# Two attention layers with routed experts over a batch of eight

A Trainium2 kernel in raw Bass, and a series of changes to it. Each change is traced through the code, then its result is given.

For each of `BATCH` = 8 sequences of 512 rows the kernel computes two attention layers, each with a mixture of eight experts, in one trip of a loop that every engine runs. TensorE does the matrix products and transposes into PSUM, ScalarE copies and takes exponentials, VectorE reduces, normalises and routes, GpSimd computes norm scales, and SP issues the DMAs. Seven PSUM banks are dealt out in advance by `bank_plan`, and each `claim` on TensorE waits for the release of the job that had the bank before; the eighth bank, `ysum`, accumulates the layer's output. The second attention runs as a software pipeline over `SLOTS` slots, in which TensorE, ScalarE and VectorE do their share of each slot in program order, and work for the next sequence is placed among them. Semaphores with per-trip counts (`PER`, `START`) order all of it.

## The inputs

The reference program's inputs, by name, type and shape:

~~~text
L0_attn_x: float32 [8, 512, 128]
L0_attn_gamma: float32 [128]
L0_attn_w_qkv: float32 [128, 3072]
L0_attn_w_out: float32 [1024, 128]
L0_attn_pm_k: float32 [16, 16, 64]
L0_attn_pm_v: float32 [16, 16, 64]
L0_ffn_Wg: float32 [8, 128, 128]
L0_ffn_Wu: float32 [8, 128, 128]
L0_ffn_Wd: float32 [8, 128, 128]
L0_ffn_Wr: float32 [128, 8]
L0_ffn_temperature: float32 [1]
L1_attn_w_qkv: float32 [128, 384]
L1_attn_w_out: float32 [128, 128]
L1_ffn_Wg: float32 [128, 8]
L1_ffn_bg: float32 [8]
L1_ffn_W1: float32 [8, 128, 128]
L1_ffn_b1: float32 [8, 128]
L1_ffn_W2: float32 [8, 128, 128]
L1_ffn_b2: float32 [8, 128]
~~~

## The kernel

This version passes the check below. Parts that the changes do not touch are left out, as marked.

~~~python
from contextlib import ExitStack
import math
import numpy as np
import concourse.bass as bass
from concourse import mybir
F32 = mybir.dt.float32
F32R = mybir.dt.float32r
BF16 = mybir.dt.bfloat16
F16 = mybir.dt.float16
ALU = mybir.AluOpType
ACT = mybir.ActivationFunctionType
AX = mybir.AxisListType.X
P = 128
BATCH = 8
S = 512
NT = S // P
H = 16
DH0 = 64
DH1 = P // H
SEG = 64
PM = 16
HH = H // 2
CH = HH // 2
NE = 8
GH = 4
NG = H // GH
VW = 32
NB = 7
MASKED = -1e30
CENTER = 1.0 / math.e
LOWER = 0.5 - math.log(4.0 / 3.0)
LOGIT_LOWER = math.log(LOWER / (1.0 - LOWER))
MROW = 96
TERMS = 6
Q_TERMS = ((0, 0, 3), (1, 3, 2), (2, 5, 1))
K_TERMS = ((1, 5), (2, 3), (3, 0))
def key_widths():
    return [S - P * i for i in range(NT)]
# ... lines 39 to 44 left out
MAX_JOBS = sized_jobs([P * (i + 1) for i in range(NT)], range(NT))
EXP_JOBS = sized_jobs(key_widths(), range(NT))
NMJ, NEJ = len(MAX_JOBS), len(EXP_JOBS)
TILE_ENDS = [max(n for n, job in enumerate(EXP_JOBS) if job[0] == i) for i in range(NT)]
PER = {
# ... lines 50 to 61 left out
    "parts_loaded0": 64, "parts_loaded1": 32, "parts_loaded2": 32, "v1_filled": 2, "v1_made": 1, "v1_copied": 1, "rough1_made": NMJ * NG, "max1": NMJ * NG,
    "max1_parts": 3 * NG, "maxT1_made": NG, "maxT1_copied": NG, "max1_stored0": 8 * NG, "max1_stored1": 8 * NG, "max1_rows0": 8 * NG, "max1_rows1": 8 * NG,
    "scores1_made": NEJ * NG, "probs1_made": NEJ * NG, "probs1_masked": NEJ * NG,
    "values1_made": NT * NG, "pv1_copied": NG, "o1_turned": NG, "o1_ready": 2 * NG, "ocT_made": 1, "ocT_copied": 1,
    "out1_added": 1, "hidden_made": 8, "gelu_made": 8, "down1_added": 8, "y1_copied": 1, "y1_turned": 1,
    "out_ready": 1, "stored": 16,
}
N1 = NMJ * NG
S_LAG = 18
V_LAG = S_LAG + 2
SLOTS = N1 + V_LAG + 3
RING = 8
LOADED = 3
TURN_X, TURN_Z = 14, 16
ROUTE_AT = 40
MAX_TURN = 2
EXPERT_AT = {2: 6, 5: 7}
def maxima_slot(g):
    return NMJ * g + NMJ - 1
def values_slot(g):
    return NMJ * g + NMJ - 1 + V_LAG
def bank_plan():
    jobs = []
    def expert(e):
        return [(("wb", e), "glu_c", e + 1), (("gate", e), "glu_a", e + 1), (("up", e), "glu_b", e + 1)]
    def q_jobs(a, heads, ahead):
        return [(("q", a, h), "q_copied", HH * a + h + 1 + ahead * PER["q_copied"]) for h in heads]
    def v_jobs(a, tiles, ahead):
        return [(("v", a, t), "v_copied", NT * a + t + 1 + ahead * PER["v_copied"]) for t in tiles]
    def rough_jobs(a, ahead):
        return [(("rough_pm", a), "max0", 9 * a + 1 + ahead * PER["max0"])] + \
               [(("rough", a, t), "max0", 9 * a + 2 + t + ahead * PER["max0"]) for t in range(NT)]
    def pv_jobs(a, c):
        return [(("pv", a, c), "oT_made", CH * a + c + 1), (("spread", a, c), "spread_copied", CH * a + c + 1)]
# ... lines 96 to 111 left out
    jobs += [("y0", "x1_ready", 1)]
    jobs += q_jobs(0, range(Q_FIRST, HH), 1)
    jobs += [("x1T", "x1T_copied", 1), ("z1", "route1", 1), ("v1", "v1_copied", 1), ("pick", "route1", 7)]
    jobs += [(("rope", j), "rope", (1, 2, 8, 9)[j]) for j in range(4)]
    jobs += [(("hidden", e), "gelu_made", e + 1) for e in range(NE) if e not in EXPERT_AT.values()]
    jobs += rough_jobs(0, 1)
    for slot in range(SLOTS):
        if slot < N1:
            jobs += [(("rough1", slot), "max1", slot + 1)]
        if 0 <= slot - S_LAG < N1:
            jobs += [(("scores1", slot - S_LAG), "probs1_made", slot - S_LAG + 1)]
        if 0 <= slot - V_LAG < N1 and (slot - V_LAG) % NEJ == TILE_ENDS[0]:
            jobs += [(("pv1", (slot - V_LAG) // NEJ), "pv1_copied", (slot - V_LAG) // NEJ + 1)]
        jobs += [(("hidden", EXPERT_AT[slot]), "gelu_made", EXPERT_AT[slot] + 1)] if slot in EXPERT_AT else []
        jobs += [("xT", "xT_copied", 1 + PER["xT_copied"])] if slot == TURN_X else []
        jobs += [("z", "route0", 1 + PER["route0"])] if slot == TURN_Z else []
        for g in range(NG):
            jobs += [(("maxT1", g), "maxT1_copied", g + 1)] if slot == maxima_slot(g) + MAX_TURN else []
            jobs += [(("o1", g), "o1_ready", 2 * g + 2)] if slot == values_slot(g) + 1 else []
    jobs += [(("maxT", 0), "maxT_copied", 1 + PER["maxT_copied"])]
    jobs += v_jobs(0, range(2), 1) + [("ocT", "ocT_copied", 1)] + v_jobs(0, range(2, NT), 1)
    jobs += [("wT", "wT_copied", 1 + PER["wT_copied"]), ("y1", "out_ready", 1)]
    plan, age, last, held = {}, list(range(NB)), {}, set()
    for job, sem, count in jobs:
        bank = next(k for k in age if k not in held)
        if job[0] == "pv1":
            held.add(bank)
        if job[0] == "o1":
            held.discard(plan["pv1", job[1]][0])
        age.remove(bank)
        age.append(bank)
        plan[job] = (bank, last.get(bank))
        last[bank] = (sem, count)
    for job, (bank, before) in plan.items():
        if before is None:
            plan[job] = (bank, (last[bank][0], last[bank][1] - PER[last[bank][0]]))
    return plan
Q_FIRST = 3
PLAN = bank_plan()
START = {"x1_ready": 1, "stored": 1, "y1_turned": 1, "y1_copied": 1}
START.update({sem: PER[sem] for bank, (sem, count) in PLAN.values() if count <= 0})
def build(nc, ins, out):
    plan = PLAN
    with ExitStack() as ctx:
        def sb(name, shape, dt):
            return ctx.enter_context(nc.sbuf_tensor(name, shape, dt))
        sem = {name: ctx.enter_context(nc.semaphore(name)) for name in PER}
        s_load = ctx.enter_context(nc.semaphore("weights_loaded"))
        s_set = ctx.enter_context(nc.semaphore("weights_prepared"))
        s_setpe = ctx.enter_context(nc.semaphore("folded_weights_made"))
        s_clear = ctx.enter_context(nc.semaphore("buffers_cleared"))
        banks = ctx.enter_context(nc.psum_tensor("banks", [P, 8, 512], F32))
        ysum = banks[:, NB, :]
        def bank(job):
            return banks[:, plan[job][0], :]
# ... lines 167 to 198 left out
        QS = sb("QS", [P, LOADED, GH, S], BF16)
        KS = sb("KS", [P, LOADED, GH, S], BF16)
# ... lines 201 to 205 left out
        PT = big[:, 8192:12288].rearrange("p (t h q) -> p t h q", t=NT, h=HH)
# ... lines 207 to 250 left out
        scratch = nc.dram_tensor("scratch", [2, TERMS, P, S], BF16, kind="Internal").ap()
        mrows0 = nc.dram_tensor("mrows0", [2, 2, HH, S], BF16, kind="Internal").ap()
        mrows1 = nc.dram_tensor("mrows1", [NG, 2, GH, S], BF16, kind="Internal").ap()
# ... lines 254 to 266 left out
        def _(sp):
            for name in staged:
                sp.dma_start(place[name], ins[name]).then_inc(s_load, 16)
            for name, t in direct.items():
                dst = t if name == "small" else t[tuple([slice(None)] * len(t.shape))]
                src = ins[name]
                if len(dst.shape) == 3:
                    src = src.rearrange("p (a b) -> p a b", a=dst.shape[1])
                sp.dma_start(dst, src).then_inc(s_load, 16)
            for name, n in START.items():
                sp.sem_inc(sem[name], n)
            sp.dma_start(xin[:, :, :], x_d[0].rearrange("(t p) d -> p t d", p=P)).then_inc(sem["x_loaded"], 16)
            def rows0(up, a):
                sp.wait_ge(sem["maxT_copied"], up("maxT_copied", a + 1))
                sp.dma_start(mrows0[a].rearrange("j h t -> (j h) t"), mT[:, :]).then_inc(sem["max_stored"], 16)
                sp.wait_ge(sem["max_stored"], up("max_stored", 16 * (a + 1)))
                sp.dma_start(QS8[MROW:MROW + 2, :, :], mrows0[a]).then_inc(sem["max_rows"], 16)
            rows0(lambda name, n: START.get(name, 0) + n, 0)
            with sp.Fori(0, BATCH) as b:
                def up(name, n):
                    return b * PER[name] + START.get(name, 0) + n
                sp.wait_ge(sem["x1_ready"], up("x1_ready", 0))
                sp.dma_start(x[:, :, :], x_d[bass.ds(b, 1), :, :].rearrange("a (t p) d -> p (a t) d", p=P)).then_inc(sem["residual_loaded"], 16)
                sp.wait_ge(sem["xn_ready"], up("xn_ready", NT))
                sp.dma_start(xin[:, :, :], x_d[bass.ds(b + 1, 1), :, :].rearrange("a (t p) d -> p (a t) d", p=P)).then_inc(sem["x_loaded"], 16)
                sp.wait_ge(sem["scores_made"], up("scores_made", NT))
                sp.nop(nofuse=True)
                rows0(up, 1)
                for part, first, n in Q_TERMS:
                    sp.wait_ge(sem["rope"], up("rope", (4, 6, 7)[part]))
                    sp.dma_start(scratch[0, first:first + n].rearrange("m p t -> p m t"),
                                 pq[:, 0, part:part + 1, :].broadcast_to([P, n, S])).then_inc(sem["parts_stored"], 16)
                for parts, first in K_TERMS:
                    sp.wait_ge(sem["rope"], up("rope", 7 + (4, 6, 7)[parts - 1]))
                    sp.dma_start(scratch[1, first:first + parts].rearrange("m p t -> p m t"), pq[:, 1, 0:parts, :]).then_inc(sem["parts_stored"], 16)
                sp.wait_ge(sem["parts_stored"], up("parts_stored", PER["parts_stored"]))
                def load_group(g):
                    for j, dst in enumerate((QS, KS)):
                        sp.dma_start(dst[0:TERMS * DH1, g % LOADED, :, :],
                                     scratch[j].rearrange("m (d h) t -> (m d) h t", h=H)[:, GH * g:GH * (g + 1), :])\
                            .then_inc(sem[f"parts_loaded{g % LOADED}"], 16)
                def rows_group(g):
                    sp.wait_ge(sem["maxT1_copied"], up("maxT1_copied", g + 1))
                    sp.dma_start(mrows1[g].rearrange("j h t -> (j h) t"), mT1[:, g % 2, :]).then_inc(sem[f"max1_stored{g % 2}"], 16)
                    sp.wait_ge(sem[f"max1_stored{g % 2}"], up(f"max1_stored{g % 2}", 16 * (g // 2 + 1)))
                    sp.dma_start(QS[MROW:MROW + 2, g % LOADED, :, :], mrows1[g]).then_inc(sem[f"max1_rows{g % 2}"], 16)
                for g in range(LOADED):
                    load_group(g)
                for g in range(NG):
                    rows_group(g)
                    if g + 2 >= LOADED and g + 2 < NG:
                        sp.wait_ge(sem["scores1_made"], up("scores1_made", NEJ * (g + 3 - LOADED)))
                        load_group(g + 2)
                sp.wait_ge(sem["scores1_made"], up("scores1_made", N1))
                sp.nop(nofuse=True)
                rows0(lambda name, n: up(name, n + PER[name]), 0)
                sp.wait_ge(sem["out_ready"], up("out_ready", 1))
                sp.dma_start(out_d[bass.ds(b, 1), :, :].rearrange("a (t p) d -> p (a t) d", p=P), yout[:, :, :]).then_inc(sem["stored"], 16)
            sp.wait_ge(sem["stored"], BATCH * PER["stored"] + START["stored"])
            sp.wait_ge(sem["max_rows"], BATCH * PER["max_rows"] + START.get("max_rows", 0) + 16)
        @block.tensor
        def _(pe):
            pe.wait_ge(s_load, 16 * loads)
            pe.wait_ge(s_set, SETUP_KEYS)
            for h in range(H):
                r, c = DH0 * (h % 2), h // 2
                rows = slice(r, r + DH0)
                mm = pe.matmul(banks[:, 2 * (h % 2) + c // 4, P * (c % 4):P * (c % 4) + P], place["wqT"][rows, P * c:P * c + P],
                               place["wkT"][rows, P * c:P * c + P], start=True, stop=True)
# ... lines 336 to 341 left out
            mm.then_inc(s_setpe, 1)
            pe.wait_ge(s_set, SETUP_ALL)
            pe.wait_ge(s_clear, CLEARED)
            def three(o, w, m, first=True, last=True):
                pe.matmul(o, w[0], m[0], start=first, stop=False, skip_group_check=True)
                pe.matmul(o, w[1], m[0], start=False, stop=False, skip_group_check=True)
                return pe.matmul(o, w[0], m[1], start=False, stop=last, skip_group_check=True)
            def turn(o, src, wait, dt=F32, rows=P):
                o = o if dt == F32 else o.bitcast(BF16)
                for t in range(NT):
                    wait(t)
                    mm = pe.transpose(o[0:rows, P * t:P * (t + 1)], src(t), (ident if dt == F32 else identb[:, :]))
                return mm
            def turn_h(up, claim):
                turn(claim("hT"), lambda t: hn[:, t, :], lambda t: pe.wait_ge(sem["h_ready"], up("h_ready", t + 1)))\
                    .then_inc(sem["hT_made"], 1)
            def queries(up, claim, a, heads):
                pe.wait_ge(sem["h_splits"], up("h_splits", 2))
                for h in heads:
                    o = claim(("q", a, h))
                    three(o, [w[:, HH * a + h, :] for w in aq], [m[:, :] for m in hTs]).then_inc(sem["q_made"], 1)
            def values0(up, claim, a, tiles):
                for t in tiles:
                    o = claim(("v", a, t))
                    three(o, [m[:, P * t:P * (t + 1)] for m in hTs], [w[:, S * a:S * (a + 1)] for w in wv])\
                        .then_inc(sem["v_made"], 1)
# ... lines 368 to 387 left out
            def turn_maxima0(up, claim, a):
                turn(claim(("maxT", a)), lambda t: mp[:, t, :, :].rearrange("p c h -> p (c h)"),
                     lambda t: pe.wait_ge(sem["max0"], up("max0", 9 * (a + 1))) if t == 0 else None,
                     BF16, rows=2 * HH).then_inc(sem["maxT_made"], 1)
            def turn_x(up, claim):
                turn(claim("xT"), lambda t: xn[:, t, :], lambda t: pe.wait_ge(sem["xn_ready"], up("xn_ready", t + 1)))\
                    .then_inc(sem["xT_made"], 1)
            def route_product(up, claim):
                z = claim("z")
                pe.wait_ge(sem["xT_copied"], up("xT_copied", 1))
                for t in range(NT):
                    mm = pe.matmul(z[:, NE * t:NE * (t + 1)], xT[:, P * t:P * (t + 1)], wr, start=True, stop=True)
                mm.then_inc(sem["z_made"], 1)
            def turn_weights(up, claim):
                turn(claim("wT"), lambda t: wp[:, t, :], lambda t: pe.wait_ge(sem["route0"], up("route0", PER["route0"])) if t == 0 else None,
                     BF16, rows=24).then_inc(sem["wT_made"], 1)
            def up_first(name, n):
                return START.get(name, 0) + n
            freed = {}
            def claim_first(job):
                before = freed.get(plan[job][0])
                if before:
                    pe.wait_ge(sem[before[0]], up_first(*before))
                name = job if isinstance(job, str) else job[0]
                freed[plan[job][0]] = {"rough_pm": ("max0", 1), "maxT": ("maxT_copied", 1),
                                       "rough": ("max0", 2 + job[-1] if name == "rough" else 0), "hT": ("hT_copied", 1), "xT": ("xT_copied", 1), "z": ("route0", 1), "wT": ("wT_copied", 1),
                                       "q": ("q_copied", job[-1] + 1 if name == "q" else 0),
                                       "v": ("v_copied", job[-1] + 1 if name == "v" else 0)}[name]
                return bank(job)
            turn_h(up_first, claim_first)
            queries(up_first, claim_first, 0, range(HH))
            rough0(up_first, claim_first, 0)
            turn_maxima0(up_first, claim_first, 0)
            turn_x(up_first, claim_first)
            route_product(up_first, claim_first)
            values0(up_first, claim_first, 0, range(NT))
            turn_weights(up_first, claim_first)
            for name, n in (("q_copied", HH), ("v_copied", NT), ("maxT_copied", 1), ("xT_copied", 1), ("wT_copied", 1)):
                pe.wait_ge(sem[name], up_first(name, n))
            with pe.Fori(0, BATCH) as b:
                def up(name, n):
                    return b * PER[name] + START.get(name, 0) + n
                def up_next(name, n):
                    return up(name, n + PER[name])
                def claim(job):
                    before = plan[job][1]
                    pe.wait_ge(sem[before[0]], up(*before))
                    return bank(job)
# ... lines 436 to 444 left out
                def down0(e):
                    pe.wait_ge(sem["glu_c"], up("glu_c", e + 1))
                    if e == 0:
                        pe.wait_ge(sem["y1_copied"], up("y1_copied", 0))
                    pe.matmul(ysum, wd[:, e, :], glc[:, e % 2, :], start=(e == 0), stop=(e == NE - 1),
                              skip_group_check=True).then_inc(sem["down0_added"], 1)
# ... lines 451 to 454 left out
                def out0(a, c):
                    pe.wait_ge(sem["oT_made"], up("oT_made", CH * a + c + 1))
                    pe.matmul(ysum, wo0[:, CH * a + c, :], oT[:, c % 2, :], start=False, stop=False,
                              skip_group_check=True).then_inc(sem["out0_added"], 1)
# ... lines 459 to 475 left out
                for a in range(2):
# ... lines 477 to 479 left out
                    pe.matmul(o, gpm[:, P * a:P * (a + 1)], hT[:, :], start=False, stop=True, skip_group_check=True)\
                        .then_inc(sem["pm_scores"], 1)
                    pe.wait_ge(sem["max_rows"], up("max_rows", 16 * (a + 1)))
                    for t in range(NT):
                        o = claim(("scores", a, t))
# ... lines 485 to 521 left out
                    if a == 0:
                        turn_maxima0(up, claim, 1)
                    down0(4 * a + 2)
                    weighted_values0(a, 3)
                    out0(a, 2)
                    expert0(4 * a + 3)
                    out0(a, 3)
                    if a == 0:
                        values0(up, claim, 1, range(NT))
                    if a:
                        queries(up_next, claim, 0, range(Q_FIRST))
                    down0(4 * a + 3)
                turn(claim("y0"), lambda t: yT[:, P * t:P * (t + 1)],
                     lambda t: pe.wait_ge(sem["y0_copied"], up("y0_copied", 1)) if t == 0 else None).then_inc(sem["y0_turned"], 1)
                queries(up_next, claim, 0, range(Q_FIRST, HH))
                turn(claim("x1T"), lambda t: xn1[:, t, :], lambda t: pe.wait_ge(sem["xn1_ready"], up("xn1_ready", t + 1)))\
                    .then_inc(sem["x1T_made"], 1)
                o = claim("z1")
                pe.wait_ge(sem["x1T_copied"], up("x1T_copied", 1))
                for t in range(NT):
                    mm = pe.matmul(o[:, NE * t:NE * (t + 1)], xT[:, P * t:P * (t + 1)], wgate, start=True, stop=True)
                mm.then_inc(sem["z1_made"], 1)
# ... lines 544 to 547 left out
                turn(claim("pick"), lambda t: rt[:, 5, t, :],
                     lambda t: pe.wait_ge(sem["route1"], up("route1", 6)) if t == 0 else None, rows=NE).then_inc(sem["pick_turned"], 1)
                pe.wait_ge(sem["splits1"], up("splits1", 2))
                for j in range(4):
# ... lines 552 to 607 left out
                for slot in range(SLOTS):
# ... lines 609 to 614 left out
                    if slot in EXPERT_AT:
                        hidden(EXPERT_AT[slot])
                        if EXPERT_AT[slot] == NE - 1:
                            down1(NE - 1)
                    if slot == TURN_X:
                        turn_x(up_next, claim)
                    if slot == TURN_Z:
                        route_product(up_next, claim)
                    for g in range(NG):
                        if slot == maxima_slot(g) + MAX_TURN:
                            turn(claim(("maxT1", g)), lambda t: mp1[:, t, :, :].rearrange("p c h -> p (c h)"),
                                 lambda t: pe.wait_ge(sem["max1_parts"], up("max1_parts", 3 * (g + 1))) if t == 0 else None,
                                 BF16, rows=2 * GH).then_inc(sem["maxT1_made"], 1)
                        if slot == values_slot(g) + 1:
                            turn(claim(("o1", g)), lambda t: ov[:, g % 2, P * t:P * (t + 1)],
                                 lambda t: pe.wait_ge(sem["pv1_copied"], up("pv1_copied", g + 1)) if t == 0 else None)\
                                .then_inc(sem["o1_turned"], 1)
                turn_maxima0(up_next, claim, 0)
                values0(up_next, claim, 0, range(2))
                turn(claim("ocT"), lambda t: o1v[:, t, :, :].rearrange("p h d -> p (h d)"),
                     lambda t: pe.wait_ge(sem["o1_ready"], up("o1_ready", 2 * NG)) if t == 0 else None).then_inc(sem["ocT_made"], 1)
                values0(up_next, claim, 0, range(2, NT))
                pe.wait_ge(sem["ocT_copied"], up("ocT_copied", 1))
                pe.matmul(ysum, wo1, ocT, start=False, stop=True, skip_group_check=True).then_inc(sem["out1_added"], 1)
                turn_weights(up_next, claim)
                turn(claim("y1"), lambda t: yT[:, P * t:P * (t + 1)],
                     lambda t: pe.wait_ge(sem["y1_copied"], up("y1_copied", 1)) if t == 0 else None).then_inc(sem["y1_turned"], 1)
        @block.scalar
        def _(scalar):
            def copy(up, dst, src, made, n, done):
                scalar.wait_ge(sem[made], up(made, n))
                scalar.activation(dst, src, ACT.Copy).then_inc(sem[done], 1)
            def queries(up, a, heads):
                for h in heads:
                    copy(up, q32[:, h, :], bank(("q", a, h)), "q_made", HH * a + h + 1, "q_copied")
            def values0(up, a, tiles):
                for t in tiles:
                    copy(up, v[:, t, :], bank(("v", a, t)), "v_made", NT * a + t + 1, "v_copied")
            def route_tanh(up):
                scalar.wait_ge(sem["route0"], up("route0", 1))
                scalar.activation(rt[:, 1, :, :], rt[:, 0, :, :], ACT.Tanh, scale=0.5).then_inc(sem["route_tanh"], 1)
            def route_exp(up):
                scalar.wait_ge(sem["route0"], up("route0", 5))
                scalar.activation(rt[:, 5, :, :], rt[:, 4, :, :], ACT.Exp, scale=10.0).then_inc(sem["route_exp"], 1)
                scalar.activation(rt[:, 6, :, :], rt[:, 4, :, :], ACT.Exp, scale=1.0 / 0.3).then_inc(sem["route_exp"], 1)
            def up_first(name, n):
                return START.get(name, 0) + n
# ... lines 662 to 667 left out
            with scalar.Fori(0, BATCH) as b:
                def up(name, n):
                    return b * PER[name] + START.get(name, 0) + n
# ... lines 671 to 708 left out
                copy(up, yT, ysum, "down0_added", NE, "y0_copied")
                queries(up_next, 0, range(HH))
                copy(up, xT[:, :], bank("x1T"), "x1T_made", 1, "x1T_copied")
                scalar.wait_ge(sem["v1_filled"], up("v1_filled", 2))
                copy(up, v1[:, :, :, 0:DH1].rearrange("p t h d -> p (t h) d"), bank("v1").rearrange("p (n d) -> p n d", d=DH1),
                     "v1_made", 1, "v1_copied")
                def gelu(e):
                    scalar.wait_ge(sem["hidden_made"], up("hidden_made", e + 1))
                    if e >= 2:
                        scalar.wait_ge(sem["down1_added"], up("down1_added", e - 1))
                    scalar.activation(act[:, e % 2, :], bank(("hidden", e)), ACT.Gelu, bias=b1T[:, e:e + 1]).then_inc(sem["gelu_made"], 1)
                for e in range(NE):
                    gelu(e)
                for slot in range(SLOTS):
                    if slot == TURN_X:
                        copy(up_next, xT[:, :], bank("xT"), "xT_made", 1, "xT_copied")
                    if slot == ROUTE_AT:
                        route_tanh(up_next)
                    if slot == ROUTE_AT + 1:
                        route_exp(up_next)
                    m = slot - S_LAG
                    if 0 <= m < N1:
                        i, h0, k, w = EXP_JOBS[m % NEJ]
                        scalar.wait_ge(sem["scores1_made"], up("scores1_made", m + 1))
                        if m >= RING:
                            g, n = (m - RING) // NEJ, (m - RING) % NEJ
                            scalar.wait_ge(sem["values1_made"], up("values1_made", NT * g + EXP_JOBS[n][0] + 1))
                        scalar.activation(ring[:, m % RING, 0:w * k], bank(("scores1", m))[:, 0:w * k], ACT.Exp)\
# ... lines 737 to 739 left out
                            if g >= 2:
                                scalar.wait_ge(sem["o1_turned"], up("o1_turned", g - 1))
                            copy(up, ov[:, g % 2, :], bank(("pv1", g)), "values1_made", NT * (g + 1), "pv1_copied")
                values0(up_next, 0, range(2))
                copy(up, ocT, bank("ocT"), "ocT_made", 1, "ocT_copied")
                values0(up_next, 0, range(2, NT))
                copy(up, yT, ysum, "out1_added", 1, "y1_copied")
        @block.gpsimd
        def _(pool):
            pool.memset(QS[:, :, :, :], 0.0).then_inc(s_clear, 1)
            pool.memset(KS[:, :, :, :], 0.0).then_inc(s_clear, 1)
            pool.memset(neg[:, :], 0.0).then_inc(s_clear, 1)
            pool.memset(half[:, :], -0.5).then_inc(s_clear, 1)
            pool.wait_ge(s_clear, 4)
            pool.memset(KS[MROW:MROW + 2, :, :, :], -1.0).then_inc(s_clear, 1)
            pool.wait_ge(s_clear, 5)
            pool.memset(neg[MROW:MROW + 2, :], -1.0).then_inc(s_clear, 1)
            pool.wait_ge(s_clear, CLEARED)
            pool.wait_ge(s_set, SETUP_ALL)
            def scales(up, layer, rms):
                s, var = f"scales{layer}", mv[:, NT * layer:NT * (layer + 1), 1]
                pool.wait_ge(sem[f"moments{layer}"], up(f"moments{layer}", NT))
                pool.nop(nofuse=True)
                pool.tensor_scalar(sc[:, 0, :], var, 1e-5, None, ALU.add).then_inc(sem[s], 1)
                pool.wait_ge(sem[s], up(s, 1))
                pool.nop(nofuse=True)
                pool.tensor_tensor(sc[:, 1, :], sc[:, 0, :], half[:, :], ALU.pow).then_inc(sem[s], 1)
                if rms:
                    pool.wait_ge(sem[s], up(s, 2))
                    pool.nop(nofuse=True)
                    pool.tensor_tensor(sc[:, 2, :], sc[:, 1, :], sc[:, 1, :], ALU.mult).then_inc(sem[s], 1)
                    pool.wait_ge(sem[s], up(s, 3))
                    pool.nop(nofuse=True)
                    pool.tensor_tensor(sc[:, 3, :], sc[:, 2, :], var, ALU.mult).then_inc(sem[s], 1)
                    pool.wait_ge(sem[s], up(s, 4))
                    pool.nop(nofuse=True)
                    pool.tensor_scalar(sc[:, 4, :], sc[:, 3, :], 1e-6, None, ALU.add).then_inc(sem[s], 1)
                    pool.wait_ge(sem[s], up(s, 5))
                    pool.nop(nofuse=True)
                    pool.tensor_tensor(sc[:, 5, :], sc[:, 4, :], half[:, :], ALU.pow).then_inc(sem[s], 1)
            def zero_windows(up):
                for w in range(2):
# ... lines 782 to 788 left out
            def up_first(name, n):
                return START.get(name, 0) + n
# ... lines 791 to 793 left out
                def up(name, n):
                    return b * PER[name] + START.get(name, 0) + n
# ... lines 796 to 833 left out
        def _(dve):
            done = [0]
            def prepare(ins_):
                done[0] += 1
                ins_.then_inc(s_set, 1)
                dve.wait_ge(s_set, done[0])
            dve.wait_ge(s_load, 16 * loads)
            gbc = place["gbc"]
            for c in range(H // 2):
# ... lines 843 to 893 left out
            def step(up, name, ins_):
                count[name] += 1
                ins_.then_inc(sem[name], 1)
                dve.wait_ge(sem[name], up(name, count[name]))
# ... lines 898 to 930 left out
            def turned_maxima0(up, a):
                dve.wait_ge(sem["maxT_made"], up("maxT_made", a + 1))
                dve.tensor_copy(mT[:, :], bank(("maxT", a)).bitcast(BF16)[0:2 * HH, 0:S]).then_inc(sem["maxT_copied"], 1)
            def split_x(up):
                dve.wait_ge(sem["xT_copied"], up("xT_copied", 1))
                split(up, xTs, xT, "x_splits", 1)
            R = [rt[:, i, :, :] for i in range(16)]
            T = [rw[:, i, :] for i in range(12)]
            def wide(t):
                return t.rearrange("p (t o) -> p t o", o=1).broadcast_to([P, NT, NE])
            def route_zone(up):
                count["route0"] = 0
                dve.wait_ge(sem["z_made"], up("z_made", 1))
                step(up, "route0", dve.tensor_scalar(R[0], bank("z")[:, 0:NT * NE].rearrange("p (t e) -> p t e", t=NT), rtemp, None, ALU.mult))
                step(up, "route0", dve.tensor_scalar(R[2], R[0], LOGIT_LOWER, None, ALU.is_ge))
                step(up, "route0", dve.scalar_tensor_tensor(R[3], R[0], 0.0, R[2], ALU.is_le, ALU.mult))
            def route_distance(up):
                dve.wait_ge(sem["route_tanh"], up("route_tanh", 1))
                step(up, "route0", dve.tensor_scalar(R[7], R[1], 0.5, 0.5 - CENTER, ALU.mult, ALU.add))
                step(up, "route0", dve.scalar_tensor_tensor(R[4], R[7], -1.0, R[7], ALU.mult, ALU.min))
            def route_sum(up):
                dve.wait_ge(sem["route_exp"], up("route_exp", 2))
                step(up, "route0", dve.tensor_tensor(R[8], R[5], R[3], ALU.mult))
                step(up, "route0", dve.reduce_sum(T[0], R[8], AX))
                step(up, "route0", dve.tensor_scalar(T[1], T[0], 1e-8, None, ALU.is_lt))
            def route_nearest(up, k):
                key, pick = ((R[4], R[11]), (R[12], R[13]))[k]
                step(up, "route0", dve.reduce_max(T[2], key, AX))
                step(up, "route0", dve.tensor_tensor(R[9], key, wide(T[2]), ALU.is_equal))
                step(up, "route0", dve.tensor_tensor(R[10], R[9], rank[:, :, :], ALU.mult))
                step(up, "route0", dve.reduce_max(T[3], R[10], AX))
                step(up, "route0", dve.tensor_tensor(pick, R[10], wide(T[3]), ALU.is_equal))
                if k == 0:
                    step(up, "route0", dve.scalar_tensor_tensor(R[12], R[11], -4.0, R[4], ALU.mult, ALU.add))
            def route_fallback(up):
                step(up, "route0", dve.tensor_tensor(R[11], R[11], R[13], ALU.add))
                step(up, "route0", dve.tensor_tensor(R[12], R[6], R[11], ALU.mult))
                step(up, "route0", dve.reduce_sum(T[4], R[12], AX))
                step(up, "route0", dve.tensor_scalar(T[5], T[4], 1e-8, None, ALU.max))
                step(up, "route0", dve.reciprocal(T[6], T[5]))
                step(up, "route0", dve.tensor_tensor(R[13], R[12], wide(T[6]), ALU.mult))
            def route_choose(up):
                step(up, "route0", dve.tensor_tensor(R[14], R[13], R[8], ALU.subtract))
                step(up, "route0", dve.tensor_tensor(R[9], R[14], wide(T[1]), ALU.mult))
                step(up, "route0", dve.tensor_tensor(R[10], R[9], R[8], ALU.add))
                step(up, "route0", dve.reduce_sum(T[7], R[10], AX))
                step(up, "route0", dve.tensor_scalar(T[8], T[7], 1e-8, None, ALU.max))
                step(up, "route0", dve.reciprocal(T[9], T[8]))
                step(up, "route0", dve.tensor_tensor(R[11], R[10], wide(T[9]), ALU.mult))
            def route_parts(up):
                step(up, "route0", dve.tensor_scalar(R[12], R[11], 0.5, None, ALU.mult))
                step(up, "route0", dve.tensor_copy(wp[:, :, 0:NE], R[12]))
                step(up, "route0", dve.tensor_tensor(R[13], R[12], wp[:, :, 0:NE], ALU.subtract))
                step(up, "route0", dve.tensor_copy(wp[:, :, NE:2 * NE], R[13]))
                step(up, "route0", dve.tensor_tensor(wp[:, :, 2 * NE:3 * NE], R[13], wp[:, :, NE:2 * NE], ALU.subtract))
                assert count["route0"] == PER["route0"], count
            def copy_weights(up):
                dve.wait_ge(sem["wT_made"], up("wT_made", 1))
                dve.tensor_copy(wT[:, :], bank("wT").bitcast(BF16)[0:24, 0:S]).then_inc(sem["wT_copied"], 1)
# ... lines 990 to 1007 left out
            with dve.Fori(0, BATCH) as b:
                def up(name, n):
                    return b * PER[name] + START.get(name, 0) + n
                def up_next(name, n):
                    return up(name, n + PER[name])
                def glu_fn(e):
                    dve.wait_ge(sem["tanh_made"], up("tanh_made", e + 1))
                    if e:
                        dve.wait_ge(sem["glu_c"], up("glu_c", e))
                    dve.scalar_tensor_tensor(glu[:, :], act[:, e % 2, :], 1.0, bank(("gate", e)), ALU.add, ALU.mult).then_inc(sem["glu_a"], 1)
                    dve.wait_ge(sem["up_made"], up("up_made", e + 1))
# ... lines 1019 to 1021 left out
                    if e >= 2:
                        dve.wait_ge(sem["down0_added"], up("down0_added", e - 1))
                    dve.tensor_tensor(glc[:, e % 2, :], glu[:, :], bank(("wb", e)), ALU.mult).then_inc(sem["glu_c"], 1)
                def normalize0(a, c):
                    n = CH * a + c
# ... lines 1027 to 1029 left out
                        dve.wait_ge(sem["out0_added"], up("out0_added", n - 1))
                    dve.tensor_tensor(oT[:, c % 2, :], bank(("pv", a, c)), spread[:, c % 2, :], ALU.mult).then_inc(sem["oT_made"], 1)
                moments0(up_next)
                for a in range(2):
                    glu_fn(4 * a)
                    glu_fn(4 * a + 1)
                    dve.wait_ge(sem["den_made"], up("den_made", a + 1))
                    if a:
                        dve.wait_ge(sem["spread_made"], up("spread_made", CH))
                    dve.wait_ge(sem["glu_c"], up("glu_c", 4 * a + 2))
                    count["rden_made"] = 3 * a
                    step(up, "rden_made", dve.reciprocal(rd[:, :], bank(("den", a))))
                    step(up, "rden_made", dve.tensor_copy(rds[0][:, :], rd[:, :]))
                    step(up, "rden_made", dve.tensor_tensor(rds[1][:, :], rd[:, :], rds[0][:, :].bitcast(F32), ALU.subtract))
                    if a == 0:
                        queries16(up, 1, range(HH))
                    glu_fn(4 * a + 2)
                    normalize0(a, 0)
                    if a == 0:
# ... lines 1049 to 1096 left out
                def normalize(g):
                    dve.wait_ge(sem["o1_turned"], up("o1_turned", g + 1))
                    o = bank(("o1", g)).rearrange("p (t h c) -> p t h c", t=NT, h=GH)
                    dve.reciprocal(rdn[:, :, :], o[:, :, :, DH1]).then_inc(sem["o1_ready"], 1)
                    dve.wait_ge(sem["o1_ready"], up("o1_ready", 2 * g + 1))
                    dve.tensor_tensor(o1v[:, :, GH * g:GH * (g + 1), :], o[:, :, :, 0:DH1],
                                      rdn[:, :, :].rearrange("p t (h o) -> p t h o", o=1).broadcast_to([P, NT, GH, DH1]), ALU.mult)\
                        .then_inc(sem["o1_ready"], 1)
                for slot in range(SLOTS):
# ... lines 1106 to 1108 left out
                        dve.reduce_max(mx1[:, 0, t, h0:h0 + k], bank(("rough1", slot))[:, 0:w * k].rearrange("p (h k) -> p h k", h=k), AX)\
                            .then_inc(sem["max1"], 1)
                    for g in range(NG):
                        if slot == maxima_slot(g):
                            dve.wait_ge(sem["max1"], up("max1", NMJ * (g + 1)))
                            count["max1_parts"] = 3 * g
                            step(up, "max1_parts", dve.tensor_copy(mp1[:, :, 0, :], mx1[:, 0, :, :]))
                            step(up, "max1_parts", dve.tensor_tensor(mx1[:, 1, :, :], mx1[:, 0, :, :], mp1[:, :, 0, :], ALU.subtract))
                            step(up, "max1_parts", dve.tensor_copy(mp1[:, :, 1, :], mx1[:, 1, :, :]))
                        if slot == maxima_slot(g) + MAX_TURN:
                            dve.wait_ge(sem["maxT1_made"], up("maxT1_made", g + 1))
                            if g >= 2:
                                dve.wait_ge(sem[f"max1_stored{g % 2}"], up(f"max1_stored{g % 2}", 16 * (g // 2)))
                            dve.tensor_copy(mT1[:, g % 2, :], bank(("maxT1", g)).bitcast(BF16)[0:2 * GH, 0:S]).then_inc(sem["maxT1_copied"], 1)
                        if slot == values_slot(g) + 2:
                            normalize(g)
                    if slot == ROUTE_AT - 1:
                        split_x(up_next)
                    if slot == TURN_Z + 1:
                        route_zone(up_next)
                    if slot == ROUTE_AT + 0:
                        route_distance(up_next)
                    if slot == ROUTE_AT + 2:
                        route_sum(up_next)
                    if slot == ROUTE_AT + 3:
                        route_nearest(up_next, 0)
                    if slot == ROUTE_AT + 4:
                        route_nearest(up_next, 1)
                    if slot == ROUTE_AT + 5:
                        route_fallback(up_next)
                    if slot == ROUTE_AT + 6:
                        route_choose(up_next)
                    if slot == ROUTE_AT + 7:
                        route_parts(up_next)
                turned_maxima0(up_next, 0)
                copy_weights(up_next)
                dve.wait_ge(sem["y1_turned"], up("y1_turned", 1))
                dve.tensor_tensor(yout[:, :, :], x1[:, :, :], bank("y1").rearrange("p (t d) -> p t d", t=NT), ALU.add)\
                    .then_inc(sem["out_ready"], 1)
SETUP_KEYS = H // 2
SETUP_ALL = SETUP_KEYS + 10 + 2 * 5 + 8 + 3
CLEARED = 6
def kernel(**inputs):
# ... lines 1152 to 1158 left out
    for name, a in arrays.items():
        feed[f"in_{name}"] = a
        ins[name] = nc.dram_tensor(f"in_{name}", a.shape, _mybir.dt.from_np(a.dtype), kind="ExternalInput").ap()
    out = nc.dram_tensor("out", (BATCH, S, P), F32, kind="ExternalOutput").ap()
# ... lines 1163 to 1165 left out
def layout(inputs):
    g = {k: np.asarray(v) for k, v in inputs.items()}
    def rows(a):
        return np.ascontiguousarray(a.transpose(1, 0, 2).reshape(a.shape[1], -1))
# ... lines 1170 to 1195 left out
    out["rank"] = np.tile(np.arange(NE, 0, -1, dtype=np.float32), (P, NT))
    r = np.arange(P)
    out["mask0"] = np.tile(np.where(np.arange(SEG)[None, :] > r[:, None] % SEG, MASKED, 0.0), (1, 1)).astype(np.float32)
    out["mask1"] = np.tile(np.where(r[None, :] > r[:, None], MASKED, 0.0), (1, NT)).astype(np.float32)
    out["selpm"] = np.where(np.arange(2 * HH)[:, None] % HH == r[None, :] // PM, -1.0, 0.0).astype(np.float32)
    out["selw"] = np.repeat(np.tile(np.eye(NE, dtype=np.float32), (3, 1)), P, 1)
    m = np.arange(32)
    out["esel"] = np.tile(np.concatenate([(m % 2 == c) for c in range(2)]).astype(np.float32), (P, 1))
# ... lines 1204 to 1216 left out
~~~

## The check

Each version is built for the chip and then run in the instruction-level simulator with its race detector on. The run must end, and the outputs must be finite and agree with the reference within bounds. A version can fail by a data race (a PSUM bank conflict among them), a semaphore race, a deadlock, NaN or inf, wrong values, a read of memory that it has not written, or a refusal by the build. The simulator fills memory that was never written with NaN and refuses most reads of bytes that still belong to an earlier tile.

## Change 1, to the kernel above

~~~diff
--- before.py
+++ after.py
@@ -420,6 +420,9 @@
             turn_maxima0(up_first, claim_first, 0)
             turn_x(up_first, claim_first)
             route_product(up_first, claim_first)
+            pe.wait_ge(s_load, 16 * (len(staged) + len(direct)))
+            pe.wait_ge(s_set, SETUP_ALL)
+            pe.wait_ge(s_clear, CLEARED)
             values0(up_first, claim_first, 0, range(NT))
             turn_weights(up_first, claim_first)
             for name, n in (("q_copied", HH), ("v_copied", NT), ("maxT_copied", 1), ("xT_copied", 1), ("wT_copied", 1)):
@@ -746,16 +749,6 @@
                 copy(up, yT, ysum, "out1_added", 1, "y1_copied")
         @block.gpsimd
         def _(pool):
-            pool.memset(QS[:, :, :, :], 0.0).then_inc(s_clear, 1)
-            pool.memset(KS[:, :, :, :], 0.0).then_inc(s_clear, 1)
-            pool.memset(neg[:, :], 0.0).then_inc(s_clear, 1)
-            pool.memset(half[:, :], -0.5).then_inc(s_clear, 1)
-            pool.wait_ge(s_clear, 4)
-            pool.memset(KS[MROW:MROW + 2, :, :, :], -1.0).then_inc(s_clear, 1)
-            pool.wait_ge(s_clear, 5)
-            pool.memset(neg[MROW:MROW + 2, :], -1.0).then_inc(s_clear, 1)
-            pool.wait_ge(s_clear, CLEARED)
-            pool.wait_ge(s_set, SETUP_ALL)
             def scales(up, layer, rms):
                 s, var = f"scales{layer}", mv[:, NT * layer:NT * (layer + 1), 1]
                 pool.wait_ge(sem[f"moments{layer}"], up(f"moments{layer}", NT))
~~~

The change deletes the GpSimd block's opening memsets of `QS`, `KS`, `neg` and `half` with their waits, and adds waits on `s_load`, `s_set` and `s_clear` before the first `values0` on TensorE. Two things are to be checked: whether `s_clear` still reaches `CLEARED` for every engine that waits on it, and whether `QS`, `KS`, `neg` and `half` are written before they are read.

Six memsets carried `.then_inc(s_clear, 1)`: `QS`, `KS`, `neg`, `half`, and the `MROW` rows of `KS` and `neg`. They are the 6 of `CLEARED`, and all are deleted. TensorE's older `pe.wait_ge(s_clear, CLEARED)` stands ahead of `turn_h`, so TensorE parks there at 0 of 6, before it comes to the added waits. That is a deadlock, but one that exists only when every other engine has also stopped.

GpSimd has not stopped. Its own waits on `s_clear` and `s_set` went with the memsets, and `scales` asks only for `NT` = 4 of `moments{layer}`. VectorE's set-up can go on, since TensorE gives `s_setpe` before it parks, and SP loads `xin` before any wait of its own. GpSimd thus comes to `pool.tensor_tensor(sc[:, 1, :], sc[:, 0, :], half[:, :], ALU.pow)`, while the -0.5 in `half` came from a deleted memset. It reads memory that was never written, and this comes before all engines are parked. `QS` loses its zeros too: loads fill rows 0 to 47, 96 and 97 only.

Verdict: it reads memory that it has not written, or goes out of bounds.

Result: the version read memory that it had not written, or went out of bounds.

~~~text
RuntimeError: Attempt to read data for sbuf tensor half (id: 56) accessed memory that's uninitialized
~~~

## Change 2, to the kernel above

~~~diff
--- before.py
+++ after.py
@@ -72,9 +72,7 @@
 SLOTS = N1 + V_LAG + 3
 RING = 8
 LOADED = 3
-TURN_X, TURN_Z = 14, 16
-ROUTE_AT = 40
-MAX_TURN = 2
+TURN_X, TURN_Z = 38, 40
 EXPERT_AT = {2: 6, 5: 7}
 def maxima_slot(g):
     return NMJ * g + NMJ - 1
@@ -126,7 +124,7 @@
         jobs += [("xT", "xT_copied", 1 + PER["xT_copied"])] if slot == TURN_X else []
         jobs += [("z", "route0", 1 + PER["route0"])] if slot == TURN_Z else []
         for g in range(NG):
-            jobs += [(("maxT1", g), "maxT1_copied", g + 1)] if slot == maxima_slot(g) + MAX_TURN else []
+            jobs += [(("maxT1", g), "maxT1_copied", g + 1)] if slot == maxima_slot(g) + 1 else []
             jobs += [(("o1", g), "o1_ready", 2 * g + 2)] if slot == values_slot(g) + 1 else []
     jobs += [(("maxT", 0), "maxT_copied", 1 + PER["maxT_copied"])]
     jobs += v_jobs(0, range(2), 1) + [("ocT", "ocT_copied", 1)] + v_jobs(0, range(2, NT), 1)
@@ -323,7 +321,6 @@
                 sp.wait_ge(sem["out_ready"], up("out_ready", 1))
                 sp.dma_start(out_d[bass.ds(b, 1), :, :].rearrange("a (t p) d -> p (a t) d", p=P), yout[:, :, :]).then_inc(sem["stored"], 16)
             sp.wait_ge(sem["stored"], BATCH * PER["stored"] + START["stored"])
-            sp.wait_ge(sem["max_rows"], BATCH * PER["max_rows"] + START.get("max_rows", 0) + 16)
         @block.tensor
         def _(pe):
             pe.wait_ge(s_load, 16 * loads)
@@ -528,9 +525,8 @@
                     out0(a, 3)
                     if a == 0:
                         values0(up, claim, 1, range(NT))
-                    if a:
-                        queries(up_next, claim, 0, range(Q_FIRST))
                     down0(4 * a + 3)
+                queries(up_next, claim, 0, range(Q_FIRST))
                 turn(claim("y0"), lambda t: yT[:, P * t:P * (t + 1)],
                      lambda t: pe.wait_ge(sem["y0_copied"], up("y0_copied", 1)) if t == 0 else None).then_inc(sem["y0_turned"], 1)
                 queries(up_next, claim, 0, range(Q_FIRST, HH))
@@ -621,7 +617,7 @@
                     if slot == TURN_Z:
                         route_product(up_next, claim)
                     for g in range(NG):
-                        if slot == maxima_slot(g) + MAX_TURN:
+                        if slot == maxima_slot(g) + 1:
                             turn(claim(("maxT1", g)), lambda t: mp1[:, t, :, :].rearrange("p c h -> p (c h)"),
                                  lambda t: pe.wait_ge(sem["max1_parts"], up("max1_parts", 3 * (g + 1))) if t == 0 else None,
                                  BF16, rows=2 * GH).then_inc(sem["maxT1_made"], 1)
@@ -722,9 +718,9 @@
                 for slot in range(SLOTS):
                     if slot == TURN_X:
                         copy(up_next, xT[:, :], bank("xT"), "xT_made", 1, "xT_copied")
-                    if slot == ROUTE_AT:
+                    if slot == TURN_Z + 1:
                         route_tanh(up_next)
-                    if slot == ROUTE_AT + 1:
+                    if slot == TURN_Z + 2:
                         route_exp(up_next)
                     m = slot - S_LAG
                     if 0 <= m < N1:
@@ -1115,30 +1111,30 @@
                             step(up, "max1_parts", dve.tensor_copy(mp1[:, :, 0, :], mx1[:, 0, :, :]))
                             step(up, "max1_parts", dve.tensor_tensor(mx1[:, 1, :, :], mx1[:, 0, :, :], mp1[:, :, 0, :], ALU.subtract))
                             step(up, "max1_parts", dve.tensor_copy(mp1[:, :, 1, :], mx1[:, 1, :, :]))
-                        if slot == maxima_slot(g) + MAX_TURN:
+                        if slot == maxima_slot(g) + 1:
                             dve.wait_ge(sem["maxT1_made"], up("maxT1_made", g + 1))
                             if g >= 2:
                                 dve.wait_ge(sem[f"max1_stored{g % 2}"], up(f"max1_stored{g % 2}", 16 * (g // 2)))
                             dve.tensor_copy(mT1[:, g % 2, :], bank(("maxT1", g)).bitcast(BF16)[0:2 * GH, 0:S]).then_inc(sem["maxT1_copied"], 1)
                         if slot == values_slot(g) + 2:
                             normalize(g)
-                    if slot == ROUTE_AT - 1:
+                    if slot == TURN_X + 2:
                         split_x(up_next)
                     if slot == TURN_Z + 1:
                         route_zone(up_next)
-                    if slot == ROUTE_AT + 0:
+                    if slot == TURN_Z + 2:
                         route_distance(up_next)
-                    if slot == ROUTE_AT + 2:
+                    if slot == TURN_Z + 4:
                         route_sum(up_next)
-                    if slot == ROUTE_AT + 3:
+                    if slot == TURN_Z + 5:
                         route_nearest(up_next, 0)
-                    if slot == ROUTE_AT + 4:
+                    if slot == TURN_Z + 6:
                         route_nearest(up_next, 1)
-                    if slot == ROUTE_AT + 5:
+                    if slot == TURN_Z + 8:
                         route_fallback(up_next)
-                    if slot == ROUTE_AT + 6:
+                    if slot == TURN_Z + 11:
                         route_choose(up_next)
-                    if slot == ROUTE_AT + 7:
+                    if slot == TURN_Z + 12:
                         route_parts(up_next)
                 turned_maxima0(up_next, 0)
                 copy_weights(up_next)
~~~

The change moves `TURN_X`, `TURN_Z` and the route steps to other slots, turns `maxT1` one slot after `maxima_slot(g)`, issues the first `queries` after the last `down0`, and removes the closing wait on `max_rows`. Two things are to be checked: whether the last `rows0` DMA into `QS8` may go without a wait at the end, and whether `bank_plan` and all engines agree on the new order.

`rows0` ends with a DMA into `QS8[MROW:MROW + 2, :, :]` that adds 16 to `max_rows`. It is called once before the loop and twice in each of 8 trips, which makes 16 + 8·32 = 272. TensorE waits for `up("max_rows", 16 * (a + 1))`, at most 7·32 + 32 = 256. The last call, in trip 7, fetches rows for a trip that does not come, so its 16 increments lie above every TensorE wait.

After that call SP waits for `out_ready`, issues the output DMA and waits for `stored`. The Trainium skill ("DMA: Bandwidth & Descriptors") says that completion is not FIFO per issuing engine, and here the wait for `stored` does not show the rise of `max_rows` by the earlier DMA into `QS8`. The program ends with the rise of `max_rows` to 272 ordered before nothing, which is a semaphore race.

`bank_plan` and TensorE both read `TURN_X`, `TURN_Z` and `maxima_slot(g) + 1`. `down0` writes `ysum`, bank 7, and claims nothing, so putting `queries` behind it keeps the sequence of claims. The order of banks agrees; the end of SP's program does not hold.

Verdict: it fails with a semaphore race.

Result: the version failed with a semaphore race.

~~~text
SemaphoreRace: The program ends on core 0 but no engine of the core is ordered after these semaphore increments. Wait for each on core 0 before the program ends (a plain Pool drain also waits for Pool's own DMAs):
  semaphore $130 max_rows: SP (I-208) (incremented it to 272)
~~~

## Change 3, to the kernel above

~~~diff
--- before.py
+++ after.py
@@ -126,7 +126,7 @@
         jobs += [("xT", "xT_copied", 1 + PER["xT_copied"])] if slot == TURN_X else []
         jobs += [("z", "route0", 1 + PER["route0"])] if slot == TURN_Z else []
         for g in range(NG):
-            jobs += [(("maxT1", g), "maxT1_copied", g + 1)] if slot == maxima_slot(g) + MAX_TURN else []
+            jobs += [(("maxT1", g), "maxT1_copied", g + 1)] if slot == maxima_slot(g) + 1 else []
             jobs += [(("o1", g), "o1_ready", 2 * g + 2)] if slot == values_slot(g) + 1 else []
     jobs += [(("maxT", 0), "maxT_copied", 1 + PER["maxT_copied"])]
     jobs += v_jobs(0, range(2), 1) + [("ocT", "ocT_copied", 1)] + v_jobs(0, range(2, NT), 1)
~~~

The change makes `bank_plan` list each `maxT1` job at `maxima_slot(g) + 1`, while TensorE and VectorE keep handling it at `maxima_slot(g) + MAX_TURN`. Two things are to be checked: whether each bank's users, `rough1`, `scores1` and `pv1` among them, are still issued in the order that `plan` records, and whether no `claim` waits for a count that depends on a later TensorE instruction.

With s for `maxima_slot(g) + 1`, `plan` lists `maxT1` in slot s and TensorE issues it in slot s + 1. The jobs that overtake it are `rough1`, `scores1`, a `pv1`, one of `hidden`, `xT` and `z` (slots 2, 5, 14 and 16 differ) and an `o1`: five at most. `bank_plan` takes the oldest of `NB` = 7 banks that is not held. A `pv1` holds one until its group's `o1`, and the next group's `pv1` comes `TILE_ENDS[0]` slots after that. Tile 0 is 512 wide and needs four jobs, so `TILE_ENDS[0]` is above 0 and one bank at most is held. The bank of `maxT1` returns with the sixth job after it or later, so on each bank the issue order is still the order of `plan`.

Each `claim` thus waits for the release of a job already issued. For slot s + 1 these are jobs of earlier slots, and VectorE's wait for `maxT1_made` stands after that slot's `reduce_max`, where it has one. The next user of the bank waits for `maxT1_copied` g + 1 and is issued after the turn. VectorE's copy finds its bank through the same `plan`.

Verdict: it passes the check.

Result: the version passed the check.

## Change 4, to the kernel above

~~~diff
--- before.py
+++ after.py
@@ -528,9 +528,8 @@
                     out0(a, 3)
                     if a == 0:
                         values0(up, claim, 1, range(NT))
-                    if a:
-                        queries(up_next, claim, 0, range(Q_FIRST))
                     down0(4 * a + 3)
+                queries(up_next, claim, 0, range(Q_FIRST))
                 turn(claim("y0"), lambda t: yT[:, P * t:P * (t + 1)],
                      lambda t: pe.wait_ge(sem["y0_copied"], up("y0_copied", 1)) if t == 0 else None).then_inc(sem["y0_turned"], 1)
                 queries(up_next, claim, 0, range(Q_FIRST, HH))
~~~

The change takes `queries(up_next, claim, 0, range(Q_FIRST))` out of the `a` loop and issues it after the last `down0` instead of before it. Two things are to be checked: whether the `q` jobs are still claimed in the order that `bank_plan` lists them relative to `y0`, and whether the `q_made`, `q_copied` and `down0_added` waits can all be met in the new order.

`down0` writes `ysum`, which is `banks[:, NB, :]`, bank 7, outside the seven that `bank_plan` deals out, and it calls no `claim`. The diff only swaps `queries` for heads 0 to 2 with `down0(7)`. The claims of heads 0 to 2, then `y0`, then the heads from `Q_FIRST` = 3 keep their sequence, and the plan still lists the latter heads after `y0`.

`down0(7)` waits for `glu_c` 8. ScalarE waits for the next image's `q_made` only after `copy(up, yT, ysum, "down0_added", NE, "y0_copied")`, which needs the eighth `down0`. No `q_copied` of these heads came before `down0(7)` in the old order either, so `glu_c` 8 cannot depend on them. The queries wait for `h_splits` and for jobs issued earlier, and a later issue takes nothing from those waits.

`out0(a, 3)` stays ahead of `down0(7)`. The Trainium skill ("TensorE: Matmul & The Clock Gate") says that MATMULs complete in program order, so `down0_added` at `NE` covers every addition of this layer to `ysum`. The `y0` turn follows both and finds `y0_copied`.

Verdict: it passes the check.

Result: the version passed the check.

## Change 5, to the kernel above

~~~diff
--- before.py
+++ after.py
@@ -1115,7 +1115,7 @@
                             step(up, "max1_parts", dve.tensor_copy(mp1[:, :, 0, :], mx1[:, 0, :, :]))
                             step(up, "max1_parts", dve.tensor_tensor(mx1[:, 1, :, :], mx1[:, 0, :, :], mp1[:, :, 0, :], ALU.subtract))
                             step(up, "max1_parts", dve.tensor_copy(mp1[:, :, 1, :], mx1[:, 1, :, :]))
-                        if slot == maxima_slot(g) + MAX_TURN:
+                        if slot == maxima_slot(g) + 1:
                             dve.wait_ge(sem["maxT1_made"], up("maxT1_made", g + 1))
                             if g >= 2:
                                 dve.wait_ge(sem[f"max1_stored{g % 2}"], up(f"max1_stored{g % 2}", 16 * (g // 2)))
~~~

The change makes VectorE wait for `maxT1_made` and copy into `mT1` at slot `maxima_slot(g) + 1`, while TensorE and `bank_plan` keep the turn at `maxima_slot(g) + MAX_TURN`. Two things are to be checked: whether TensorE can reach the `maxT1` turn without any VectorE work placed after that wait, and whether the half of `mT1` being overwritten has already been stored by its DMA.

With s for `maxima_slot(g) + 1`, VectorE reduces `rough1` of slot s (group 3 has none there) and then waits for `maxT1_made`, which TensorE gives in slot s + 1. The turn's own input, `max1_parts` 3(g + 1), was finished by VectorE in slot s - 1. Seven banks go round and at most one is held by a `pv1`, so a claim waits for a job at least six back. Before the turn, slot s + 1 holds at most `rough1`, `scores1`, `pv1`, one of `hidden`, `xT` and `z`, and an `o1`. The `rough1` jobs waited for are those up to slot s, already reduced; an `o1` or `z` of slot s is too recent to be waited for.

ScalarE depends on VectorE's slots at 40 (`route0` 1, made in slot 17) and 41 (`route0` 5, made in slot 40). TensorE needs ScalarE's slots up to s; if s is 41 or more, VectorE's slot 40 is behind it.

Groups 2 and 3 still wait for 16 of `max1_stored{g % 2}` before overwriting their half of `mT1`. For groups 0 and 1, SP waited for the old store before its closing `rows0`, whose `max_rows` TensorE awaits before VectorE's second `den_made`.

Verdict: it passes the check.

Result: the version passed the check.
